# A change to a kernel

A Trainium2 kernel in raw Bass. Each change is traced through the code before it is run; then its result is given, and at the end why.

## The inputs

From the reference program:

~~~python
kernel_name = 'mk_vit_tower_cls_d1_tok_img768_r4_fd944c'
~~~

The reference program's inputs, by name, type and shape:

~~~text
x: float32 [16, 3, 96, 96]
cls_tok: float32 [1, 1, 192]
L0_tok_W: float32 [192, 3, 16, 16]
L0_tok_b: float32 [192]
L0_attn_W_q: float32 [192, 192]
L0_attn_W_k: float32 [192, 192]
L0_attn_W_v: float32 [192, 192]
L0_attn_W_o: float32 [192, 192]
L0_ffn_Wg: float32 [192, 8]
L0_ffn_bg: float32 [8]
L0_ffn_W1: float32 [8, 192, 768]
L0_ffn_b1: float32 [8, 768]
L0_ffn_W2: float32 [8, 768, 192]
L0_ffn_b2: float32 [8, 192]
~~~

## The kernel

This version passes the check below. Parts that the changes do not touch are left out, as marked.

~~~python
import concourse.bass as bass
from concourse import mybir
from contextlib import ExitStack, nullcontext
F32 = mybir.dt.float32
BF16 = mybir.dt.bfloat16
FP16 = mybir.dt.float16
F32R = mybir.dt.float32r
I32 = mybir.dt.int32
U32 = mybir.dt.uint32
ALU = mybir.AluOpType
ACT = mybir.ActivationFunctionType
AX = mybir.AxisListType
IMAGES = 16
SEQ = 37
GROUP = 3
TOK = GROUP * SEQ
N = IMAGES * SEQ
TILES = -(-N // TOK)
# ... lines 19 to 21 left out
HEADS, HD = 12, 16
LH = 3
LD = LH * HD
HALF = 2 * LD
QUADS = HEADS // LH
UNITS = QUADS * GROUP
KC = 6
E = 8
F = 768
FC = F // 128
EPS = 1e-5
BLK = 128
CAP = -(-N // BLK) * BLK
MAXB = CAP // BLK
SPARE = E * CAP
NB = (2 * N - E) // BLK + E
MINB = -(-2 * N // BLK)
C_TOK, C_GATE, C_IDX, C_X = 0, 1, 3, 3 + E
PAY = C_X + D
XIN = PAY + DB
# ... lines 42 to 50 stand in the diff
T_EXP, T_ROW, T_TURN, T_LIVE, T_END, T_COLS = 0, NB, 2 * NB, 3 * NB, 3 * NB + 1, 3 * NB + 3
FIRST_PARTS = {"ident": ((128, 128), F32), "image": ((TOK, GROUP), F32)}
REST_PARTS = {
    "ident_half": ((128, 128), BF16), "mask": ((TOK, SEQ + 1), BF16), "head_mask": ((HALF, LH), F32),
    "quad_mask": ((HALF, 2), F32), "pick": ((TOK, SEQ), F32), "w_o": ((HALF, 2, D), F32),
    "w_g": ((HALF + 1, 2, E), F32), "iota": ((1, E), BF16), "before": ((TOK, TOK + 1), BF16),
    "ones_half": ((TOK, 128), BF16), "tok_ids": ((TOK, TILES), U32), "row_base": ((1, E), BF16),
    "steps": ((128, MAXB), F32), "lower8": ((128, E, E), F32), "block_ids": ((128, NB2 + 2 * NB), F32),
    "b2": ((128, D), F32), "expert_ids": ((128, 2 + BLK), F32),
}
def part_words(shape, dt):
    n = mybir.dt.size(dt)
# ... lines 63 to 65 left out
def words(parts):
    return sum(part_words(shape, dt) for shape, dt in parts.values())
# ... lines 68 to 78 left out
def vit_block(nc, patches, w_tok, tok_rows, w_qkv, rope, packed_first, packed_rest, w1_a, w1_bb, w1_b, b1, w2,
              pad_rows, out):
    xs = nc.dram_tensor("dispatched", (SPARE + BLK, PAY), F32, kind="Internal").ap()
    ctx = ExitStack()
    with ctx:
        def sem(name):
            return ctx.enter_context(nc.semaphore(name))
        bank = [ctx.enter_context(nc.psum_tensor(f"bank{i}", [128, 512], F32)) for i in range(8)]
# ... lines 87 to 103 left out
        ident_sb, image_sb = (part(first_pack, FIRST_PARTS, k) for k in FIRST_PARTS)
# ... lines 105 to 169 left out
        early = Region(nc, w_at + EARLY * WCOLS * 4, top)
        wqkv_sb = early("wqkv_sb", [HALF, 2, 3 * D])
        rope_sb = early("rope_sb", [TOK, 2, D])
        qk = early("qk", [TOK, TILES, 2 * D])
        vp = early("vp", [TOK, TILES, QUADS, GROUP, PC])
        first = Region(nc, early.at, top)
        x_sb = first("x_sb", [128, TILES, KC, TOK])
        wtok_sb = first("wtok_sb", [128, KC, D])
        tokrows_sb = first("tokrows_sb", [TOK, D])
        third = Region(nc, first.at, top)
        hn = third("hn", [TOK, TILES, D])
        second = Region(nc, early.at, first.at)
        hnt = second("hnt", [HALF, 2, 2, TOK])
        ropec = second("ropec", [TOK, 2, 2 * D])
# ... lines 184 to 190 stand in the diff
        ld_w = sem("ld_w")
        warm_set = sem("warm_set")
        ld_embed = sem("ld_embed")
        ld_attn = sem("ld_attn")
        ld_rope = sem("ld_rope")
        ld_const = sem("ld_const")
        ld_rest = sem("ld_rest")
        embed_done = sem("embed_done")
        h_copied = sem("h_copied")
        veps_ready = sem("veps_ready")
        rstd_ready = sem("rstd_ready")
        hn_ready = sem("hn_ready")
# ... lines 203 to 211 left out
        ks_ready = sem("ks_ready")
        qs_ready = sem("qs_ready")
        s_done = sem("s_done")
        less_ready = sem("less_ready")
        p_ready = sem("p_ready")
        pt_done = sem("pt_done")
        pt_copied = sem("pt_copied")
        pv_done = sem("pv_done")
        am_ready = sem("am_ready")
        aot_done = sem("aot_done")
        aot_copied = sem("aot_copied")
# ... lines 223 to 230 left out
        row_ready = sem("row_ready")
# ... lines 232 to 240 left out
        b1_hi = sem("b1_hi")
        b1_lo = sem("b1_lo")
# ... lines 243 to 250 left out
        xhi_ready = sem("xhi_ready")
        xlo_ready = sem("xlo_ready")
        gate_ready = sem("gate_ready")
        l1_done = sem("l1_done")
        gelu_done = sem("gelu_done")
        ht_done = sem("ht_done")
        hthi_ready = sem("hthi_ready")
        htlo_ready = sem("htlo_ready")
        l2_done = sem("l2_done")
        y1_ready = sem("y1_ready")
        y_ready = sem("y_ready")
        added = [sem(f"added{b}") for b in range(2)]
# ... lines 263 to 268 stand in the diff
            return lambda b: engine.If(live > b) if b >= MINB else nullcontext()
        block = ctx.enter_context(nc.Block())
        @block.sync
        def _(sp):
            sp.dma_start(wtok_sb[:, :, :], w_tok).then_inc(ld_w, 16)
            sp.dma_start(x_sb[:, 0], patches[0]).then_inc(ld_x[0], 16)
            sp.dma_start(tokrows_sb[:, :], tok_rows).then_inc(ld_embed, 16)
            for t in range(1, TILES):
                sp.dma_start(x_sb[:, t], patches[t]).then_inc(ld_x[t], 16)
            sp.dma_start(first_pack[:, :], packed_first).then_inc(ld_const, 16)
            sp.dma_start(wqkv_sb[:, :, :], w_qkv).then_inc(ld_attn, 16)
            sp.dma_start(rope_sb[:, :, :], rope).then_inc(ld_rope, 16)
# ... lines 281 to 288 left out
            for e in range(EARLY - 1):
                load_raw(e)
            for s in range(2):
                rows = xs.rearrange("(a p) c -> p a c", p=BLK)[:, s::2, :]
                sp.dma_start(rows, pad_rows[:, s:s + 1, :].to_broadcast([BLK, rows.shape[1], PAY])).then_inc(padded, 16)
            load_raw(EARLY - 1)
# ... lines 295 to 301 left out
            for e in range(EARLY, E):
# ... lines 303 to 321 left out
        def _(pool):
# ... lines 323 to 327 left out
            def split_w2(e):
                pool.wait_ge(w2_hi, e + 1)
                hl = we[:, e, W2_HL:WCOLS].rearrange("p (f c) -> p f c", c=2 * D)
                whole = raw[e][:, W2_HL:WCOLS].rearrange("p (f c) -> p f c", c=2 * D)
                nc.gpsimd.tensor_tensor(hl[:, :, D:2 * D], whole[:, :, D:2 * D], hl[:, :, 0:D], ALU.subtract)\
                    .then_inc(lo_pool, 1)
# ... lines 334 to 339 left out
            def bias_rows(e0, e1):
                if e1 > EARLY:
# ... lines 342 to 344 left out
            def dispatch(t, choices=(0, 1)):
                n = ROWS[t]
                pool.wait_ge(row_ready, t + 1)
# ... lines 348 to 358 left out
            nc.gpsimd.tensor_copy(vp[:, :, :, :, LD].rearrange("p t q i -> p (t q) i"),
                                  image_sb[:, :].unsqueeze(1).to_broadcast([TOK, TILES * QUADS, GROUP]))\
                .then_inc(ones_ready, 1)
            for t in range(TILES):
                n = ROWS[t]
                pool.wait_ge(rope_ready, t + 1)
                nc.gpsimd.tensor_tensor(qk[0:n, t, :], ropec[0:n, t % 2, :], ropes[0:n, t % 2, :], ALU.add)\
                    .then_inc(qk_ready, 1)
            pool.wait_ge(b1_hi, 1)
            nc.gpsimd.tensor_tensor(b1lo_sb[:, :], b1raw_sb[:, :], b1hi_sb[:, :], ALU.subtract).then_inc(b1_lo, 1)
            pool.wait_ge(b1_lo, 1)
# ... lines 370 to 377 stand in the diff
            split_w2(4)
            root(4, 1)
            dispatch(1)
            dispatch(2)
            root(5, 1)
            for t in range(TILES - 3, TILES):
                dispatch(t)
            bias_rows(EARLY, E)
            pool.wait_ge(out_first, 16 * TILES)
            used = blocks_in_use(pool)
            pool.wait_ge(turns_ready, 1)
# ... lines 389 to 403 left out
        def _(pe):
            mm = nc.tensor.matmul
            tr = nc.tensor.transpose
            pe.wait_ge(warm_set, 1)
            for _ in range(WARM):
                mm(bank[6][:, 0:4 * 128], warm[:, :], warm[:, :].unsqueeze(1).to_broadcast([HALF, 4, 128]), start=True,
                   stop=True)
            pe.wait_ge(ld_w, 16)
            for t in range(TILES):
                n = ROWS[t]
                pe.wait_ge(ld_x[t], 16)
                for k in range(KC):
                    last = mm(bank[t][0:n, 0:D], x_sb[:, t, k, 0:n], wtok_sb[:, k, :], start=(k == 0),
                              stop=(k == KC - 1))
                last.then_inc(embed_done, 1)
            def normal_t(t):
                n = ROWS[t]
                bk = bank[4 + t % 2]
# ... lines 422 to 425 left out
                tr(bk[0:HALF, 0:n], hn[0:n, t, 0:HALF], ident_sb[0:n, 0:n])
                tr(bk[0:HALF, TOK:TOK + n], hn[0:n, t, HALF:D], ident_sb[0:n, 0:n]).then_inc(hnt_done, 1)
            def project(t):
# ... lines 429 to 432 left out
                for f in range(2):
                    last = mm(bank[6 + b][0:n, 0:2 * D], hnt[:, b, f, 0:n], wqkv_sb[:, f, 0:2 * D], start=(f == 0),
                              stop=(f == 1))
                last.then_inc(qk_done, 1)
                if t >= 2:
                    pe.wait_ge(v_ready, t - 1)
                for f in range(2):
                    last = mm(bank[2 + b][0:n, 0:D], hnt[:, b, f, 0:n], wqkv_sb[:, f, 2 * D:3 * D], start=(f == 0),
                              stop=(f == 1))
                last.then_inc(v_done, 1)
            def fill(bk, times):
                for _ in range(times):
                    mm(bank[bk][:, 0:4 * 128], identh_sb[0:TOK, :],
                       onesh_sb[:, :].unsqueeze(1).to_broadcast([TOK, 4, 128]), start=True, stop=True)
            pe.wait_ge(ld_const, 16)
            normal_t(0)
            pe.wait_ge(ld_attn, 16)
            for t in range(TILES - 1):
                normal_t(t + 1)
                project(t)
            def qk_t(t):
                n = ROWS[t]
                pe.wait_ge(qk_ready, t + 1)
                if t == 0:
                    pe.wait_ge(rope_ready, TILES - 1)
# ... lines 458 to 465 stand in the diff
                              ident_sb[0:n, 0:n])
                last.then_inc(qkt_done, 1)
            def scores(t):
                ni = ROWS[t] // SEQ
# ... lines 470 to 475 stand in the diff
                   start=True, stop=False)
                pe.wait_ge(qs_ready, t + 1)
                pe.wait_ge(ks_ready, t + 1)
                for f in range(2):
                    o = s[:, f * 2 * TOK:(f + 1) * 2 * TOK].rearrange("p (q c) -> p q c", c=TOK)
                    for i in range(ni):
                        c = slice(SEQ * i, SEQ * i + SEQ)
                        last = mm(o[:, :, c], qs[:, f, i, :, :].rearrange("p l k -> p (l k)"), ks[:, :, f, c], start=False,
                                  stop=(f == 1 and i == ni - 1))
                last.then_inc(s_done, 1)
            def probs_t(t):
                n = ROWS[t]
                if t >= 1:
# ... lines 489 to 498 stand in the diff
                ni = n // SEQ
                if t == 0:
                    pe.wait_ge(ones_ready, 1)
                    pe.wait_ge(v_ready, TILES)
# ... lines 503 to 509 stand in the diff
                    last = mm(o[:, 0:ni, q % 2, :], pt[0:n, q, :], vp[0:n, t, q, 0:ni, :], start=True, stop=True)
                    if q % 2 == 1:
# ... lines 512 to 518 stand in the diff
                    pe.wait_ge(rope_ready, TILES)
                for f in range(2):
                    pe.wait_ge(am_ready, 2 * t + f + 1)
                    for i in range(ni):
                        c = f * TOK + SEQ * i
                        last = mm(bank[7][0:HALF, c:c + SEQ], am[:, f, i, :, :].rearrange("p g d -> p (g d)"), pick_sb[:, :],
                                  start=True, stop=True)
                last.then_inc(aot_done, 1)
            def out_project(t):
                n, b = ROWS[t], t % 2
                o = bank[7][0:n, 2 * TOK:2 * TOK + D]
                pe.wait_ge(aot_copied, t + 1)
                mm(o, ident_sb[0:n, 0:n], h[0:n, t, :], start=True, stop=False)
                for f in range(2):
                    last = mm(o, aot[:, b, f, 0:n], wo_sb[:, f, :], start=False, stop=(f == 1))
                last.then_inc(wo_done, 1)
            def gates_t(t):
                n = ROWS[t]
                pe.wait_ge(hn_ready, TILES + t + 1)
                if t >= 1:
                    pe.wait_ge(chosen_ready, t)
                tr(bank[5][0:HALF, 0:n], pay[0:n, t, C_X:C_X + HALF], ident_sb[0:n, 0:n])
                tr(bank[5][0:HALF, TOK:TOK + n], pay[0:n, t, C_X + HALF:PAY], ident_sb[0:n, 0:n])\
                    .then_inc(hnt_done, 1)
            def logits(t):
                n, b = ROWS[t], t % 2
                pe.wait_ge(hnt_copied, TILES + t + 1)
                if t == 0:
                    pe.wait_ge(ones_row, 1)
                    mm(bank[5][0:TOK, IO:IO + E], onesh_sb[0:1, 0:TOK], iota_sb, start=True, stop=True)
                o = bank[5][0:n, LG:LG + E]
                mm(o, hn2t[0:HALF, b, 0, 0:n], wg_sb[0:HALF, 0, :], start=True, stop=False)
                mm(o, hn2t[:, b, 1, 0:n], wg_sb[:, 1, :], start=False, stop=True).then_inc(lg_done, 1)
# ... lines 552 to 561 stand in the diff
                        mm(o, onesh_sb[0:ROWS[u], 0:n], chosen[0:ROWS[u], u, j, :], start=False, stop=False)
                mm(o, onesh_sb[0:1, 0:n], rowbase_sb, start=False, stop=True).then_inc(rank_done, 1)
            pe.wait_ge(ld_rest, 16)
# ... lines 565 to 599 stand in the diff
                              start=(t == 0 and j == 0), stop=(t == TILES - 1 and j == 1))
            last.then_inc(count_done, 1)
            fill(3, 12)
            pe.wait_ge(table_ready, 1)
            def block_t(b):
                pe.wait_ge(xin_ld[b % 2], 32 * (b // 2 + 1))
                if b >= 1:
                    pe.wait_ge(xlo_ready, b)
                tr(bank[0][:, 0:BLK], xin[:, b % 2, C_X:C_X + DA], ident_sb[:, :])
                tr(bank[0][:, BLK:2 * BLK], xin[:, b % 2, C_X + DA:XIN], ident_sb[:, :]).then_inc(xt_done, 1)
            def layer1(b, expert):
                pe.wait_ge(xlo_ready, b + 1)
                for hf in range(2):
# ... lines 613 to 615 left out
                    for i, (x, c) in enumerate(parts):
                        rows = x.shape[0]
                        w = we[0:rows, bass.ds(expert, 1), c + hf * FH:c + hf * FH + FH].rearrange("p e c -> p (e c)")
                        last = mm(bank[1 + hf][:, 0:FH], x[:, :], w, start=(i == 0), stop=(i == 4))
                    last.then_inc(l1_done, 1)
            def hidden_t(b):
                for q, (f0, f1) in enumerate(((0, 4), (4, FC))):
# ... lines 623 to 625 left out
                    for f in range(f0, f1):
                        last = tr(bank[3 + q][:, (f - f0) * 128:(f - f0) * 128 + 128], hid[:, f * 128:f * 128 + 128],
                                  ident_sb[:, :])
                    last.then_inc(ht_done, 1)
# ... lines 630 to 645 left out
            fill(3, FILL_TABLE)
            pe.wait_ge(scattered, 32 * TILES)
            fill(3, FILL_LANDED)
            pe.wait_ge(early_free, 1)
            block_t(0)
            fill(3, FILL_FIRST)
# ... lines 652 to 672 left out
        def _(act):
            fn = nc.scalar.activation
            def normal_copy(t):
# ... lines 676 to 679 left out
                fn(hnt[:, t % 2, :, 0:n],
                   bank[4 + t % 2][0:HALF, 0:2 * TOK].rearrange("p (f s) -> p f s", s=TOK)[:, :, 0:n], ACT.Copy)\
                    .then_inc(hnt_copied, 1)
            def v_parts(t):
                n = ROWS[t]
                act.wait_ge(v_done, t + 1)
                for i in range(n // SEQ):
                    last = fn(vp[0:n, t, :, i, 0:LD], bank[2 + t % 2][0:n, 0:D].rearrange("p (q d) -> p q d", d=LD),
                              ACT.Copy, scale=image_sb[0:n, i:i + 1])
                last.then_inc(v_ready, 1)
            def round_w1(e):
                act.wait_ge(w_raw[e], 64)
                fn(we[:, e, A_HI:A_HI + F], raw[e][:, A_LO:A_LO + F], ACT.Copy)
                fn(we[:, e, B_HI:B_HI + F], raw[e][:, B_HI:B_HI + F], ACT.Copy).then_inc(w1_hi, 1)
            def round_w2(e):
# ... lines 695 to 697 left out
                fn(hl[:, :, 0:D], whole[:, :, D:2 * D], ACT.Copy).then_inc(w2_hi, 1)
            act.wait_ge(fixed, 1)
            fn(preload[:, :], nhalf[:, :], ACT.Exp)
# ... lines 701 to 703 left out
            for t in range(TILES - 1):
                normal_copy(t + 1)
                v_parts(t)
                if t == 1:
                    act.wait_ge(b1_raw, 16)
                    fn(b1hi_sb[:, :], b1raw_sb[:, :], ACT.Copy).then_inc(b1_hi, 1)
                    act.wait_ge(ld_rest, 16)
                    fn(b2hi_sb[:, :], b2_sb[:, :], ACT.Copy).then_inc(b2_hi, 1)
# ... lines 712 to 714 left out
                    round_w2(0)
            def copy_k(t):
                n = ROWS[t]
                act.wait_ge(qkt_done, t + 1)
                if t >= 1:
                    act.wait_ge(s_done, t)
                else:
                    act.wait_ge(ld_rest, 16)
                k = bank[1][0:HALF, 0:2 * TOK].rearrange("p (f s) -> p f s", s=TOK)[:, :, 0:n]
                for g in range(2):
                    last = fn(ks[:, g, :, 0:n], k, ACT.Copy, scale=quadmask_sb[:, g:g + 1])
                last.then_inc(ks_ready, 1)
# ... lines 727 to 733 stand in the diff
                if t >= 1:
                    act.wait_ge(pv_done, 2 * t)
                fn(pt[0:n, :, :], bank[2][0:n, 0:4 * TOK].rearrange("p (q s) -> p q s", s=TOK), ACT.Copy)\
                    .then_inc(pt_copied, 1)
# ... lines 738 to 743 stand in the diff
                   ACT.Copy).then_inc(aot_copied, 1)
            def copy_h(t):
                n = ROWS[t]
                act.wait_ge(hn_ready, TILES + t + 1)
                fn(h[0:n, t, :], bank[7][0:n, 2 * TOK:2 * TOK + D], ACT.Copy).then_inc(h2_ready, 1)
            def copy_second(t):
                n, b = ROWS[t], t % 2
                act.wait_ge(hnt_done, TILES + t + 1)
                if t >= 2:
                    act.wait_ge(lg_done, t - 1)
                fn(hn2t[0:HALF, b, :, 0:n],
                   bank[5][0:HALF, 0:2 * TOK].rearrange("p (f s) -> p f s", s=TOK)[:, :, 0:n], ACT.Copy)\
                    .then_inc(hnt_copied, 1)
            def gate_exp(t):
                n = ROWS[t]
                act.wait_ge(gneg_ready, t + 1)
                fn(gexp[0:n, t, :], gmax[0:n, t, :], ACT.Exp, bias=gneg[0:n, t:t + 1],
# ... lines 761 to 785 stand in the diff
            gate_exp(TILES - 1)
            for e in range(EARLY, E):
                round_w2(e)
                round_w1(e)
            def tokens_high(b):
                act.wait_ge(xt_done, b + 1)
                if b >= 1:
                    act.wait_ge(l1_done, 2 * b)
                fn(xahi[:, :], bank[0][:, 0:BLK], ACT.Copy)
                fn(xb1[:, :], bank[0][:, BLK:2 * BLK], ACT.Copy)
                fn(xb2[0:DB, :], bank[0][0:DB, BLK:2 * BLK], ACT.Copy).then_inc(xhi_ready, 1)
            def gelu(b, halves=(0, 1)):
                for hf in halves:
# ... lines 799 to 803 left out
                    fn(hid[:, hf * FH:hf * FH + FH], bank[1 + hf][:, 0:FH], ACT.Gelu).then_inc(gelu_done, 1)
            def hidden_high(b):
                for q, (f0, f1) in enumerate(((0, 4), (4, FC))):
# ... lines 807 to 809 left out
                    fn(hthi[:, f0:f1, :], bank[3 + q][:, 0:(f1 - f0) * 128].rearrange("p (f s) -> p f s", s=128),
                       ACT.Copy).then_inc(hthi_ready, 1)
            def output_cross(b):
# ... lines 813 to 816 left out
                fn(y1[:, :], bank[6 + b % 2][:, D:2 * D], ACT.Copy, scale=gblk[:, b:b + 1]).then_inc(y1_ready, 1)
            fn(preload[:, :], nhalf[:, :], ACT.Gelu)
# ... lines 819 to 834 left out
        def _(dve):
# ... lines 836 to 846 left out
            def norm_apply(t, rnd):
                n = ROWS[t]
                c = slice(t, t + 1)
                dve.wait_ge(rstd_ready, rnd * TILES + t + 1)
                if rnd == 0:
                    v.tensor_scalar(hn[0:n, t, :], h[0:n, t, :], mv[0:n, t, 0:1], rstd[0:n, c], ALU.subtract,
                                    ALU.mult).then_inc(hn_ready, 1)
                    return
                v.tensor_scalar(pay[0:n, t, C_X:PAY], bank[7][0:n, 2 * TOK:2 * TOK + D], mv[0:n, t, 0:1], rstd[0:n, c], ALU.subtract,
                                ALU.mult).then_inc(hn_ready, 1)
            v.memset(warm, 1.0).then_inc(warm_set, 1)
            v.memset(nhalf[:, :], -0.5).then_inc(fixed, 1)
            def split_w1a(e):
                dve.wait_ge(w1_hi, e + 1)
                v.tensor_tensor(we[:, e, A_LO:A_LO + F], raw[e][:, A_LO:A_LO + F], we[:, e, A_HI:A_HI + F],
                                ALU.subtract)
# ... lines 863 to 865 left out
            def split_w1(e):
                split_w1a(e)
                split_w1b(e)
            for t in range(TILES + 1):
# ... lines 870 to 877 left out
                if t >= 1:
                    norm_apply(t - 1, 0)
            def split_w2(e):
                dve.wait_ge(w2_hi, e + 1)
                hl = we[:, e, W2_HL:WCOLS].rearrange("p (f c) -> p f c", c=2 * D)
                whole = raw[e][:, W2_HL:WCOLS].rearrange("p (f c) -> p f c", c=2 * D)
                v.tensor_tensor(hl[:, :, D:2 * D], whole[:, :, D:2 * D], hl[:, :, 0:D], ALU.subtract)\
                    .then_inc(lo_dve, 1)
            def split_b2():
                dve.wait_ge(b2_hi, 1)
                v.scalar_tensor_tensor(out=b2hl_sb[:, :], in0=b2hi_sb[:, :].bitcast(F32), scalar=expertids_sb[:, 0:1],
                                       in1=b2_sb[:, :], op0=ALU.mult, op1=ALU.add).then_inc(b2_split, 1)
            def rope(t):
# ... lines 891 to 895 left out
                v.tensor_tensor(ropec[0:n, b, :].rearrange("p (a c) -> p a c", a=2), x,
                                rope_sb[0:n, 0, :].unsqueeze(1).to_broadcast([n, 2, D]), ALU.mult)
                x = bank[6 + b][0:n, 0:2 * D].rearrange("p (c s) -> p c s", s=2)
                turned = ropes[0:n, b, :].rearrange("p (c s) -> p c s", s=2)
                sn = rope_sb[0:n, 1, :].rearrange("p (c s) -> p c s", s=2)
                for a in range(2):
                    for s in range(2):
                        cs = slice(a * D // 2, (a + 1) * D // 2)
                        last = v.tensor_tensor(turned[:, cs, s], x[:, cs, 1 - s], sn[:, :, s], ALU.mult)
                last.then_inc(rope_ready, 1)
            def spread_q(t):
                n = ROWS[t]
                dve.wait_ge(qkt_done, t + 1)
                if t >= 1:
                    dve.wait_ge(s_done, t)
                m = 2 * n // SEQ
                if n == TOK:
                    q = bank[6][0:HALF, 0:2 * TOK].rearrange("p (u s) -> p u s", s=SEQ)
                    o = qs[:, :, :, :, :].rearrange("p f i l s -> p (f i) l s")
                else:
                    q = bank[6][0:HALF, 0:2 * TOK].rearrange("p (f s) -> p f s", s=TOK)[:, :, 0:SEQ]
                    o = qs[:, :, 0, :, :]
                v.tensor_tensor(o, q.unsqueeze(2).to_broadcast([HALF, m, LH, SEQ]),
                                headmask_sb[:, :].unsqueeze(1).unsqueeze(3).to_broadcast([HALF, m, LH, SEQ]), ALU.mult)\
                    .then_inc(qs_ready, 1)
            def less_max(t):
                n = ROWS[t]
# ... lines 923 to 932 stand in the diff
                    s, p = (a.rearrange("p (q c) -> p q c", c=TOK)[:, :, 0:SEQ] for a in (s, p))
                step(v.tensor_reduce(smax[:, 0:u], s, AX.X, ALU.max))
                v.tensor_tensor(p, s, smax[:, 0:u].unsqueeze(2).to_broadcast([TOK, u, SEQ]), ALU.subtract)\
                    .then_inc(less_ready, 1)
            def norm_out(t):
                ni = ROWS[t] // SEQ
                o = [bank[3 + f][0:TOK, 0:2 * GROUP * PC].rearrange("p (u c) -> p u c", c=PC) for f in range(2)]
                r = rsum[:, :].rearrange("p (f u) -> p f u", f=2)
                m = 2 * ni
                us = slice(0, m)
                for f in range(2):
                    dve.wait_ge(pv_done, 2 * t + f + 1)
                    last = v.reciprocal(r[:, f, us], o[f][:, us, LD])
                step(last)
                if t >= 1:
                    dve.wait_ge(aot_done, t)
                for f in range(2):
                    for l in range(LH):
                        to = am[:, f, 0:ni, :, l * HD:(l + 1) * HD].rearrange("p i g d -> p (i g) d")
                        last = v.scalar_tensor_tensor(to, o[f][:, us, l * HD:(l + 1) * HD], image_sb[:, l:l + 1],
                                                      r[:, f, us].unsqueeze(2).to_broadcast([TOK, m, HD]),
                                                      op0=ALU.mult, op1=ALU.mult)
                    last.then_inc(am_ready, 1)
            def second_stats(t):
                n = ROWS[t]
                dve.wait_ge(wo_done, t + 1)
                norm_stats(t, bank[7][0:n, 2 * TOK:2 * TOK + D])
            def choose(t):
                n = ROWS[t]
                lg = bank[5][0:n, LG:LG + E]
                idx = pay[0:n, t, C_IDX:C_IDX + E].bitcast(U32)
                dve.wait_ge(lg_done, t + 1)
                v.max(gmax[0:n, t, :], lg)
                v.tensor_reduce(gneg[0:n, t:t + 1], lg, AX.X, ALU.max, negate=True).then_inc(gneg_ready, 1)
                dve.wait_ge(gneg_ready, t + 1)
                step(v.max_index(idx, gmax[0:n, t, :], lg))
                v.tensor_tensor(chosen[0:n, t, :, :], bank[5][0:n, IO:IO + E].unsqueeze(1).to_broadcast([n, 2, E]),
                                idx[:, 0:2].unsqueeze(2).to_broadcast([n, 2, E]), ALU.is_equal)\
# ... lines 971 to 984 stand in the diff
            rope(0)
            rope(1)
            rope(2)
            rope(3)
            split_w1a(0)
# ... lines 990 to 1001 stand in the diff
                    dve.wait_ge(b1_lo, 1)
                    v.memset(hn2t[HALF:HALF + 1, :, 1, :], 1.0).then_inc(ones_row, 1)
# ... lines 1004 to 1027 stand in the diff
            dve.wait_ge(count_done, 1)
            step(v.tensor_tensor(over[:, :, :], bank[0][:, 0:E].unsqueeze(2).to_broadcast([128, E, MAXB]),
                                 steps_sb[:, :].unsqueeze(1).to_broadcast([128, E, MAXB]), ALU.is_gt))
            step(v.tensor_reduce(blocks[:, :], over[:, :, :], AX.X, ALU.add))
            v.tensor_scalar(rest[:, :], blocks[:, :], -float(BLK), float(CAP), ALU.mult, ALU.add)
            step(v.tensor_tensor(blocks8[:, :, :], lower8_sb[:, :, :],
                                 blocks[:, :].unsqueeze(1).to_broadcast([128, E, E]), ALU.mult))
            step(v.tensor_reduce(ends[:, :], blocks8[:, :, :], AX.X, ALU.add))
            step(v.tensor_tensor(passed[:, 0, :, :], blockids_sb[:, 0:NB].unsqueeze(2).to_broadcast([128, NB, E]),
                                 ends[:, :].unsqueeze(1).to_broadcast([128, NB, E]), ALU.is_ge))
            step(v.tensor_tensor(passed[:, 1, :, :], passed[:, 0, :, :],
                                 rest[:, :].unsqueeze(1).to_broadcast([128, NB, E]), ALU.mult))
            step(v.tensor_reduce(tmp_nb[:, :, :], passed[:, :, :, :], AX.X, ALU.add))
            step(v.scalar_tensor_tensor(out=tmp_nb[:, 1, :], in0=blockids_sb[:, 0:NB], scalar=float(BLK),
                                        in1=tmp_nb[:, 1, :], op0=ALU.mult, op1=ALU.add))
# ... lines 1043 to 1050 left out
            step(v.tensor_tensor(same[:, 1:NB], same[:, 1:NB], blockids_sb[:, NB2 + NB + 1:NB2 + 2 * NB], ALU.mult))
# ... lines 1052 to 1054 left out
            v.tensor_scalar(tablei[:, T_END:T_END + 2], finals[:, :], 16.0, 16.0, ALU.mult, ALU.add).then_inc(turns_ready, 1)
            for e in range(EARLY, E):
                split_w1(e)
                split_w2(e)
# ... lines 1059 to 1063 left out
            def block_gates(b):
# ... lines 1065 to 1068 left out
                step(v.scalar_tensor_tensor(out=gsel[:, b % 2, :], in0=x[:, C_IDX:C_IDX + 2].bitcast(U32),
                                            scalar=table[:, b:b + 1], in1=x[:, C_GATE:C_GATE + 2],
                                            op0=ALU.is_equal, op1=ALU.mult))
# ... lines 1072 to 1079 left out
            def output(b):
# ... lines 1081 to 1083 left out
                v.scalar_tensor_tensor(out=y[:, b % 2, :], in0=bank[6 + b % 2][:, 0:D], scalar=gblk[:, b:b + 1],
                                       in1=y1[:, :], op0=ALU.mult, op1=ALU.add).then_inc(y_ready, 1)
# ... lines 1086 to 1098 left out
def packed(parts, arrays):
    import numpy as np
    assert list(parts) == list(arrays)
    rows = []
    for name, (shape, dt) in parts.items():
# ... lines 1104 to 1107 left out
        rows.append(room)
    return np.ascontiguousarray(np.concatenate(rows, axis=1)).view(np.float32)
# ... lines 1110 to 1196 left out
~~~

## The check

Each version is built for the chip and then run in the instruction-level simulator with its race detector on. The run must end, and the outputs must be finite and agree with the reference within bounds. A version can fail by a data race, a semaphore race, a deadlock, NaN or inf, wrong values, a read of memory that it has not written, or a refusal by the build. The simulator fills memory that was never written with NaN and refuses most reads of bytes that still belong to an earlier tile. The race detector takes semaphore waits and drains, with what follows from them, as order. Queue order serves between TensorE's matmuls and transposes, except in the row-tile case below; on another engine it does not order a compute instruction's write after an earlier compute instruction's read, whatever the distance. It also counts as data races, when nothing orders them, two engines on one PSUM bank and 32-partition quadrant, reads included; two matmuls from different row tiles of one tiling mode into one bank and quadrant; and two Pool instructions in which different Q7 cores both read or both write the same 16 partitions, the cores being counted from each operand's start partition. A wait on an engine's compute instruction covers its earlier compute instructions. Most reads of SBUF or PSUM bytes last written under another tensor's name are refused, padding included.

## Change 1, to the kernel above

~~~diff
--- before.py
+++ after.py
@@ -42,9 +42,9 @@
 A_HI, A_LO, B_HI, B_LO, W2_HL = 0, F, 2 * F, 3 * F, 4 * F
 WCOLS = 4 * F + FC * 2 * D
 EARLY = 6
-LG, IO, RK = 2 * TOK, 2 * TOK + E, 2 * TOK
+LG, IO, RK = 2 * TOK, 2 * TOK + E, 4 * TOK
 PC = LD + 1
-FILL_PROBS, FILL_VALUES, FILL_ATTENDED, FILL_TABLE, FILL_LANDED, FILL_FIRST = 1, 1, 2, 20, 7, 5
+FILL_PROBS, FILL_VALUES, FILL_TABLE, FILL_LANDED, FILL_FIRST = 6, 3, 20, 7, 5
 WARM = 10
 FH = F // 2
 NB2 = NB + NB % 2
@@ -184,7 +184,7 @@
         ropes = second("ropes", [TOK, 2, 2 * D])
         qs = second("qs", [HALF, 2, GROUP, LH, SEQ])
         ks = second("ks", [HALF, 2, 2, TOK])
-        probs = second("probs", [TOK, QUADS, TOK])
+        probs = second("probs", [TOK, 2, QUADS, TOK])
         pt = second("pt", [TOK, QUADS, TOK])
         am = second("am", [TOK, 2, GROUP, 2, LD])
         ld_x = [sem(f"ld_x{t}") for t in range(TILES)]
@@ -263,6 +263,8 @@
         turns_ready = sem("turns_ready")
         fixed = sem("fixed")
         dve_step = sem("dve_step")
+        def ranks_bank(t):
+            return bank[(0, 0, 0, 2, 1, 6)[t]]
         def blocks_in_use(engine):
             engine.wait_ge(table_ready, 1)
             live = engine.value_load(tablei[0:1, T_LIVE:T_LIVE + 1], min_val=MINB, max_val=NB)
@@ -370,8 +372,8 @@
             bias_rows(0, EARLY)
             for t in range(3):
                 split_w1(t + 1)
+                split_w2(t + 1)
                 root(t, 1)
-                split_w2(t + 1)
             split_w1(4)
             root(3, 1)
             dispatch(0)
@@ -458,8 +460,6 @@
                 else:
                     pe.wait_ge(qs_ready, t)
                     pe.wait_ge(ks_ready, t)
-                if t >= 5:
-                    pe.wait_ge(row_ready, t - 4)
                 for c in range(4):
                     at = TOK * (c % 2)
                     last = tr(bank[(6, 1)[c // 2]][0:HALF, at:at + n], qk[0:n, t, HALF * c:HALF * c + HALF],
@@ -470,6 +470,8 @@
                 s = bank[0][0:TOK, 0:4 * TOK]
                 if t >= 1:
                     pe.wait_ge(less_ready, t)
+                if t >= 5:
+                    pe.wait_ge(row_ready, t - 4)
                 whole = s.rearrange("p (u k) -> p u k", k=SEQ) if ni == GROUP else \
                     s.rearrange("p (q c) -> p q c", c=TOK)[:, :, 0:SEQ]
                 mm(whole, identh_sb[0:TOK, 0:TOK], mask_sb[:, 0:SEQ].unsqueeze(1).to_broadcast([TOK, QUADS * ni, SEQ]),
@@ -489,10 +491,11 @@
                     pe.wait_ge(pt_copied, t)
                 else:
                     pe.wait_ge(v_ready, TILES - 1)
-                fill(2, 4 if t == 0 else FILL_PROBS)
+                if t == 0:
+                    fill(2, FILL_PROBS)
                 pe.wait_ge(p_ready, t + 1)
                 for q in range(QUADS):
-                    last = tr(bank[2][0:n, TOK * q:TOK * q + TOK], probs[:, q, 0:n], ident_sb[0:TOK, 0:TOK])
+                    last = tr(bank[2][0:n, TOK * q:TOK * q + TOK], probs[:, t % 2, q, 0:n], ident_sb[0:TOK, 0:TOK])
                 last.then_inc(pt_done, 1)
             def values(t):
                 n = ROWS[t]
@@ -503,7 +506,8 @@
                     pe.wait_ge(hnt_copied, TILES)
                 else:
                     pe.wait_ge(am_ready, 2 * t)
-                fill(3, FILL_VALUES)
+                if t == 0:
+                    fill(3, FILL_VALUES)
                 pe.wait_ge(pt_copied, t + 1)
                 for q in range(QUADS):
                     o = bank[3 + q // 2][0:TOK, 0:2 * GROUP * PC].rearrange("p (i g c) -> p i g c", g=2, c=PC)
@@ -512,7 +516,6 @@
                         last.then_inc(pv_done, 1)
             def attended_t(t):
                 ni = ROWS[t] // SEQ
-                fill(2, FILL_ATTENDED)
                 if t >= 1:
                     pe.wait_ge(h2_ready, t)
                 else:
@@ -552,10 +555,13 @@
             def ranks(t):
                 n = ROWS[t]
                 pe.wait_ge(chosen_ready, t + 1)
-                pe.wait_ge(ks_ready, min(TILES, t + 5))
-                if t >= 1:
-                    pe.wait_ge(row_ready, t)
-                o = bank[1][0:n, RK:RK + E]
+                if t < 3:
+                    pe.wait_ge(less_ready, min(TILES, t + 5))
+                    if t >= 1:
+                        pe.wait_ge(row_ready, t)
+                else:
+                    pe.wait_ge((pt_copied, ks_ready, qs_ready)[t - 3], TILES)
+                o = ranks_bank(t)[0:n, RK:RK + E]
                 for j in range(2):
                     mm(o, before_sb[0:n, 0:n], chosen[0:n, t, j, :], start=(j == 0), stop=False)
                     for u in range(t):
@@ -565,35 +571,40 @@
             fill(0, 3)
             qk_t(0)
             project(TILES - 1)
+            scores(0)
+            qk_t(1)
             for i in range(TILES):
-                scores(i)
+                probs_t(i)
+                if i + 1 < TILES:
+                    scores(i + 1)
                 if i >= 1:
                     attended_t(i - 1)
-                if i >= 2:
-                    gates_t(i - 2)
-                if i + 1 < TILES:
-                    qk_t(i + 1)
+                values(i)
+                if i >= 3:
+                    ranks(i - 3)
                 if i >= 1:
                     out_project(i - 1)
                 if i >= 2:
+                    gates_t(i - 2)
+                if i + 2 < TILES:
+                    qk_t(i + 2)
+                if i >= 2:
                     logits(i - 2)
-                probs_t(i)
-                if i >= 3:
-                    ranks(i - 3)
-                values(i)
+            attended_t(TILES - 1)
+            gates_t(TILES - 2)
             ranks(TILES - 3)
-            gates_t(TILES - 2)
-            attended_t(TILES - 1)
+            out_project(TILES - 1)
             logits(TILES - 2)
-            out_project(TILES - 1)
-            fill(2, 2)
+            fill(3, 2)
             ranks(TILES - 2)
-            fill(2, 3)
+            fill(3, 3)
             gates_t(TILES - 1)
-            fill(2, 1)
+            fill(3, 1)
             logits(TILES - 1)
-            fill(2, 2)
+            fill(3, 2)
             ranks(TILES - 1)
+            pe.wait_ge(less_ready, TILES)
+            pe.wait_ge(row_ready, 3)
             for t in range(TILES):
                 for j in range(2):
                     last = mm(bank[0][:, 0:E], onesh_sb[0:ROWS[t], :], chosen[0:ROWS[t], t, j, :],
@@ -727,7 +738,7 @@
             def exps(t):
                 n = ROWS[t]
                 act.wait_ge(less_ready, t + 1)
-                fn(probs[:, :, 0:n], probs[:, :, 0:n], ACT.Exp).then_inc(p_ready, 1)
+                fn(probs[:, t % 2, :, 0:n], probs[:, t % 2, :, 0:n], ACT.Exp).then_inc(p_ready, 1)
             def turned(t):
                 n = ROWS[t]
                 act.wait_ge(pt_done, t + 1)
@@ -738,6 +749,8 @@
             def copy_attended(t):
                 n, b = ROWS[t], t % 2
                 act.wait_ge(aot_done, t + 1)
+                if t == 0:
+                    act.wait_ge(b1_lo, 1)
                 if t >= 2:
                     act.wait_ge(wo_done, t - 1)
                 fn(aot[:, b, :, 0:n], bank[7][0:HALF, 0:2 * TOK].rearrange("p (f s) -> p f s", s=TOK)[:, :, 0:n],
@@ -761,25 +774,30 @@
                    accum_out=gsum[0:n, t:t + 1]).then_inc(gexp_ready, 1)
             copy_k(0)
             v_parts(TILES - 1)
+            exps(0)
+            copy_k(1)
             for i in range(TILES):
-                if i >= 1:
-                    copy_attended(i - 1)
+                turned(i)
+                if i >= 3:
+                    gate_exp(i - 3)
                 if i >= 2:
-                    copy_second(i - 2)
-                exps(i)
-                if i + 1 < TILES:
-                    copy_k(i + 1)
-                turned(i)
-                if i >= 2:
-                    gate_exp(i - 2)
+                    copy_h(i - 2)
                 if i + 1 < EARLY:
                     round_w1(i + 1)
                 if i >= 1:
-                    copy_h(i - 1)
+                    copy_attended(i - 1)
+                if i + 1 < TILES:
+                    exps(i + 1)
                 if i + 1 < EARLY:
                     round_w2(i + 1)
+                if i >= 2:
+                    copy_second(i - 2)
+                if i + 2 < TILES:
+                    copy_k(i + 2)
+            gate_exp(TILES - 3)
+            copy_h(TILES - 2)
+            copy_attended(TILES - 1)
             copy_second(TILES - 2)
-            copy_attended(TILES - 1)
             gate_exp(TILES - 2)
             copy_h(TILES - 1)
             copy_second(TILES - 1)
@@ -923,10 +941,10 @@
                 ni = n // SEQ
                 u = QUADS * ni
                 dve.wait_ge(s_done, t + 1)
-                if t >= 1:
-                    dve.wait_ge(pt_done, t)
+                if t >= 2:
+                    dve.wait_ge(pt_done, t - 1)
                 s = bank[0][0:TOK, 0:4 * TOK]
-                p = probs[:, :, :].rearrange("p q c -> p (q c)")
+                p = probs[:, t % 2, :, :].rearrange("p q c -> p (q c)")
                 if ni == GROUP:
                     s, p = (a.rearrange("p (u k) -> p u k", k=SEQ) for a in (s, p))
                 else:
@@ -971,14 +989,15 @@
                     .then_inc(chosen_ready, 1)
             def rows(t):
                 n = ROWS[t]
-                rowsel = bank[1][0:n, RK + E:RK + 3 * E].rearrange("p (j e) -> p j e", e=E)
-                grec = bank[1][0:n, RK + 3 * E:RK + 3 * E + 1]
+                bk = ranks_bank(t)
+                rowsel = bk[0:n, RK + E:RK + 3 * E].rearrange("p (j e) -> p j e", e=E)
+                grec = bk[0:n, RK + 3 * E:RK + 3 * E + 1]
                 dve.wait_ge(gexp_ready, t + 1)
                 dve.wait_ge(rank_done, t + 1)
                 step(v.reciprocal(grec, gsum[0:n, t:t + 1]))
                 v.tensor_tensor(pay[0:n, t, C_GATE:C_GATE + 2], gexp[0:n, t, 0:2], grec.to_broadcast([n, 2]), ALU.mult)
                 step(v.tensor_tensor(rowsel, chosen[0:n, t, :, :],
-                                     bank[1][0:n, RK:RK + E].unsqueeze(1).to_broadcast([n, 2, E]), ALU.mult))
+                                     bk[0:n, RK:RK + E].unsqueeze(1).to_broadcast([n, 2, E]), ALU.mult))
                 with nc.allow_low_precision("row numbers are whole and small"):
                     v.tensor_reduce(rowu[0:n, t, :], rowsel, AX.X, ALU.add).then_inc(row_ready, 1)
             dve.wait_ge(ld_rope, 16)
@@ -990,12 +1009,22 @@
             rope(4)
             spread_q(0)
             rope(TILES - 1)
+            less_max(0)
+            spread_q(1)
             for i in range(TILES):
+                if i + 1 < TILES:
+                    less_max(i + 1)
+                norm_out(i)
+                if i >= 3:
+                    rows(i - 3)
                 if i >= 1:
-                    norm_out(i - 1)
-                less_max(i)
-                if i + 1 < TILES:
-                    spread_q(i + 1)
+                    second_stats(i - 1)
+                if i + 2 < TILES:
+                    spread_q(i + 2)
+                if i >= 2:
+                    choose(i - 2)
+                if i >= 1:
+                    norm_apply(i - 1, 1)
                 if i == 0:
                     split_w1b(0)
                     split_b2()
@@ -1004,24 +1033,15 @@
                     v.tensor_copy(pay[:, :, C_TOK].bitcast(U32), tokids_sb)
                 if i == 1:
                     split_w2(0)
-                if i >= 1:
-                    second_stats(i - 1)
-                if i >= 2:
-                    choose(i - 2)
-                if i >= 3:
-                    rows(i - 3)
-                if i >= 1:
-                    norm_apply(i - 1, 1)
-            norm_out(TILES - 1)
+            split_w1a(EARLY - 1)
             rows(TILES - 3)
-            split_w1a(EARLY - 1)
             dve.wait_ge(aot_done, TILES)
             v.memset(xb2[DB:DB + 2, :].bitcast(F32), 1.0).then_inc(early_free, 1)
+            second_stats(TILES - 1)
             choose(TILES - 2)
+            norm_apply(TILES - 1, 1)
+            rows(TILES - 2)
             split_w1b(EARLY - 1)
-            second_stats(TILES - 1)
-            rows(TILES - 2)
-            norm_apply(TILES - 1, 1)
             split_w2(EARLY - 1)
             choose(TILES - 1)
             rows(TILES - 1)
~~~

### Trace

1. The hunks, in order.
 - Constants: `RK` moves from 222 to `4 * TOK` = 444; fill counts change.
 - `probs` becomes `[TOK, 2, QUADS, TOK]`.
 - `ranks_bank(t)` gives banks 0, 0, 0, 2, 1, 6.
 - Pool: `split_w2(t + 1)` goes before `root(t, 1)`.
 - PE: the `row_ready, t - 4` wait goes from `qk_t` to `scores`; `probs_t` indexes `t % 2`; fills are thinned; `ranks` gets new waits and banks; the loop is reordered; the late fills use bank 3; two waits precede the counts in bank 0.
 - ACT: `exps` indexes `t % 2`; `copy_attended(0)` waits `b1_lo`; the loop is reordered.
 - DVE: `less_max` waits `pt_done, t - 1`; `rows` uses `ranks_bank`; the loop and tail are reordered.

2. Sizes. N = 592, TILES = 6, ROWS five times 111 then 37, D = 192, HALF = 96. `RK + 3*E + 1` = 469, inside 512 columns. At 4 bytes, `second` holds hnt 1776, ropec 3072, ropes 3072, qs 2664, ks 1776, probs 3552, pt 1776, am 2304: 19992 bytes. Its limit `first.at` lies past x_sb 15984, wtok 4608, tokrows 768 = 21360. It fits if the default dtype is 4 bytes wide, which hidden lines set. `am` now ends inside wtok, so it overlays memory that PE finished with at embedding.

3. Does double-buffered `probs` race? `less_max(t)` writes slot t%2 after `dve.wait_ge(pt_done, t - 1)`, meaning `probs_t(t-2)` is complete, the last reader of that slot. For t=5 slot 1 was read by tile 3, and pt_done 4 covers it. `exps(t)` waits less_ready t+1 and `probs_t(t)` waits p_ready t+1. At t=5 both use columns 0:37. `smax` is rewritten by `less_max(t+1)` after s_done t+2, and `scores(t+1)` waited `less_ready, t+1`; ordered.

4. Bank 0 is now shared by scores (0:444) and ranks 0 to 2 (444:469). The Trainium skill's PSUM page says a start flag clears bits for the whole bank in the quadrants written, so no group may be open across another group's start in the same bank and quadrants. PE order is `scores(4)`, then `ranks(0)` at i=3; `scores(5)`, `ranks(1)` at i=4; `ranks(2)` at i=5. Each group is closed before the next starts, and bits, not data, are cleared.

5. Bank 0 engine collisions. `ranks(0)` waits less_ready min(6,5) = 5, so `less_max(4)` has finished. `rows(0)` waits rank_done 1. `scores(5)` waits less_ready 5 and row_ready 1, so DVE is off the bank. `less_max(5)` waits s_done 6. `ranks(1)` waits less_ready 6 and row_ready 1, `ranks(2)` row_ready 2. Counts wait less_ready 6 and row_ready 3. The DVE rewrite of `rowsel` in `rows(1)` after the read in `rows(0)` is ordered through row_ready 1, `ranks(1)` and rank_done 2.

6. The other rank banks. `ranks(3)`, bank 2: pt_copied 6 means `turned(5)` is off it, and no later fill targets bank 2 before the block phase. `ranks(4)`, bank 1: ks_ready 6 means `copy_k(5)` is done. `ranks(5)`, bank 6: qs_ready 6 means `spread_q(5)` is done. The dropped row_ready wait for t≥3 guarded only bank sharing, which is gone. `rows` in these banks has at most one PSUM tensor input per instruction and fp32 outputs there, legal by that PSUM page. Expert layers reach banks 1, 2 and 6 after `scattered, 32 * TILES`, hence after the dispatches that wait row_ready 6.

7. Late `fill(3, ...)`: bank 3 was read by `norm_out(5)`. The fills follow `attended_t(5)`, which waits am_ready 12, so the bank is free. In `values(0)` the fill of bank 3 follows v_ready 6 and hnt_copied 6. In `probs_t(0)` the fill of bank 2 follows v_ready 5, and tile 4 was the last V tile there.

8. Prologue. PE: `qk_t(0)`, `project(5)`, `scores(0)`, `qk_t(1)`. `qk_t(1)` waits qs_ready 1 and ks_ready 1, from `spread_q(0)` and `copy_k(0)`, both early. DVE's `less_max(0)` waits s_done 1; `spread_q(1)` waits qkt_done 2 and s_done 1. ACT: `copy_k(0)`, `v_parts(5)`, `exps(0)`, `copy_k(1)`. No cycle.

9. A middle trip, i=3. PE `probs_t(3)` needs p_ready 4 (ACT trip 2). `scores(4)` needs qs_ready and ks_ready 5 (trip 2). `attended_t(2)` needs am_ready 6 (DVE trip 2) and h2_ready 2: ACT `copy_h(1)` in trip 3 after `turned(3)` and `gate_exp(0)`; it needs hn_ready 8, DVE's `norm_apply(1,1)` at the end of trip 2. `values(3)` needs am_ready 6 and pt_copied 4. `ranks(0)` needs chosen_ready 1, trip 2. `out_project(2)` needs aot_copied 3, trip 3 before `exps(4)`. `gates_t(1)` needs chosen_ready 1. `qk_t(5)` needs spread and copy of tile 4. `logits(1)` needs `copy_second(1)`, after `exps(4)` and its less_ready 5. DVE trip 3 starts with `less_max(4)`, which needs only `scores(4)`. All edges go backward.

10. Pool. `root(0)` now follows `split_w2(1)`, which waits w2_hi 2 from `round_w2(1)` in ACT trip 0; the first ACT wait depending on `root(0)` is `copy_h(0)` in trip 2. `root(1)` needs `round_w2(2)`, trip 1; `copy_h(1)` is in trip 3. `root(2)` needs trip 2's rounds; `copy_h(2)` is in trip 4. `root(4)` follows `dispatch(0)` (row_ready 1, DVE trip 3) and `split_w2(4)` (ACT trip 3), before `norm_apply(4,1)` in trip 5. `root(5)` follows `dispatch(2)`, row_ready 3 from trip 5, before the tail `norm_apply`. No cycle.

11. The i==0 DVE body now follows `norm_out(0)`. Formerly am_ready came after its `dve.wait_ge(b1_lo, 1)`, so `copy_attended(0)` inherited that order. Could `aot` overlay b1 staging? Its placement is left out, but the added `act.wait_ge(b1_lo, 1)` restores exactly that edge. b1_lo needs b1_hi and the Pool work ahead of it, such as the copy into `vp` and the rope adds, none of which needs ACT's main loop, so it cannot hang. `ones_row` and `pay` token writes still precede `norm_apply(0,1)` in trip 1 on DVE and the first `logits` in PE trip 2. `split_b2`, perhaps needed by `bias_rows`, waits only on work that does not need that Pool step.

12. Bank 7: `attended_t(t)` waits h2_ready t, and `copy_h` waits hn_ready, so stats, apply and copy are all done. Bank 5: `gates_t(t)` waits chosen_ready t; `logits` waits the copy. `rsum` and `am`: `values(t)` waits am_ready 2t and `norm_out(t)` waits pv_done and aot_done t.

13. Tail. PE `attended_t(5)` needs h2_ready 5: `copy_h(4)` after `gate_exp(3)`, fed by `choose(3)` and `norm_apply(4,1)` in DVE trip 5. `ranks(3)` feeds `rows(3)`. `out_project(5)` feeds `second_stats(5)`; `logits(4)` feeds `choose(4)`, then `norm_apply(5,1)`, then `rows(4)` with `ranks(4)`. `gates_t(5)` needs that apply, ahead of `rows(4)` in DVE order. `choose(5)`, `gate_exp(5)`, `ranks(5)`, `rows(5)` follow. It drains. The early weights' DVE splits keep their relative order.

14. Weighing: no fault is established. The riskiest new access is rank work beside scores in bank 0, closed by `pe.wait_ge(less_ready, min(TILES, t + 5))` with the row_ready waits in `scores` and before the counts. Remaining doubt lies in hidden overlays and hidden waits. The forecast is a pass.

Verdict before the run: it passes the check (chance of passing: 85 in 100).

### Result

The version passed the check. It also gave the right result on a Trainium2 chip.

## Why change 1 passed

A near version failed with a data race:

~~~text
RaceCondition: Single-core race (core 0)
WRITE(aot_59) without proper synchronization with prior op READ(b1hi_sb_79) which is Pool instruction #21, but this WRITE is only synchronized with Pool instructions through #18.
Prior Instruction I-612 :  PL TensorTensor wait:S[b1_hi]>=1 out=[dt.float32r@b1lo_sb_51_set:[[768, 8], [1, 768]]] in=[dt.float32@b1raw_sb_64_set:[[768, 8], [1, 768]], dt.float32r@b1hi_sb_79_set:[[768, 8], [1, 768]]] op=AluOpType.subtract  update:S[b1_lo]++1
[cut]
~~~

From that version to this one:

~~~diff
--- before.py
+++ after.py
@@ -750,4 +750,6 @@
                 n, b = ROWS[t], t % 2
                 act.wait_ge(aot_done, t + 1)
+                if t == 0:
+                    act.wait_ge(b1_lo, 1)
                 if t >= 2:
                     act.wait_ge(wo_done, t - 1)
~~~

The easiest place to break was `copy_attended(0)`, whose write of `aot` shares memory with `b1hi_sb`. The declarations are left out; the overlap comes from the message, which sets WRITE(aot_59) against a read of b1hi_sb_79 by Pool instruction #21. I-612 is the subtract into `b1lo_sb` that increments `b1_lo`.

Before the change, `norm_out(0)` ran in DVE trip 1, after trip 0's `dve.wait_ge(b1_lo, 1)`. Its `am_ready` led to `attended_t(0)` and `aot_done`, so `copy_attended(0)` inherited the order. The change puts `norm_out(0)` ahead of that wait, and the inherited edge is gone. In the near version the write was ordered with Pool only through #18, three short of #21.

Here ACT itself runs `act.wait_ge(b1_lo, 1)` at `t == 0`. That covers #21, and later ACT writes of `aot` follow it. The rule is the check's: semaphore waits and what follows from them count as order. The new wait cannot block: its producer waits for `b1_hi`, which ACT issues before its main loop, and the printed Pool work ahead of it is the copy into `vp` and the rope adds, which need nothing from ACT's main loop.

The bank 0 sharing holds too: `ranks` waits for `less_ready`, and `scores(5)` and the counts wait for `row_ready`.

The trace in hindsight. Step 11 decided it: it saw that `norm_out(0)` now precedes the `b1_lo` wait, asked whether `aot` overlays the b1 staging, and found the edge restored by `act.wait_ge(b1_lo, 1)`. The near version's message settles that open doubt: `aot` does overlap `b1hi_sb`. Step 14 ranked the bank 0 sharing as riskiest instead; steps 4 and 5 close that with the right waits. Recounted, the bare byte sums of step 2, 19992 for `second` against 21360, and the end column 469 of the rank work (`grec` in `rows`) hold. Step 2 rested on a 4-byte default and a `D` that are left out, and step 11 on the unseen placement of `aot`; the run bears out that the version builds and is ordered.

To carry over. When a reorder moves an instruction ahead of a wait that sat earlier on its engine, list every later writer that inherited that wait through its semaphores, and check that each writer into overlaid memory still has a wait covering the old reader.
